# A change to a kernel

A Trainium2 kernel in raw Bass for eight cores. Each change is traced through the code before it is run; then its result is given, and at the end why.

## The inputs

From the reference program:

~~~python
kernel_name = 'mk_decoder_postln_d1_seqx_r4_c0ace6'
~~~

The reference program's inputs, by name, type and shape, before any split over the cores:

~~~text
x: float32 [4, 512, 256]
ctx_512: float32 [4, 1024, 128]
L0_attn_Wq: float32 [256, 1024]
L0_attn_Wk: float32 [256, 1024]
L0_attn_Wv: float32 [256, 1024]
L0_attn_Wo: float32 [1024, 256]
L0_attn_bo: float32 [256]
L0_xattn_Wk: float32 [256, 256]
L0_xattn_bk: float32 [256]
L0_xattn_Wq: float32 [256, 256]
L0_xattn_bq: float32 [256]
L0_xattn_Wv: float32 [256, 256]
L0_xattn_bv: float32 [256]
L0_xattn_Wck: float32 [128, 256]
L0_xattn_bck: float32 [256]
L0_xattn_Wcq: float32 [256, 256]
L0_xattn_bcq: float32 [256]
L0_xattn_Wcv: float32 [128, 256]
L0_xattn_bcv: float32 [256]
L0_xattn_Wp: float32 [256, 256]
L0_xattn_bp: float32 [256]
L0_ffn_w1: float32 [1024, 256]
L0_ffn_conv_w: float32 [1024, 1, 3]
L0_ffn_conv_b: float32 [1024]
L0_ffn_w2: float32 [256, 1024]
~~~

## The kernel

This version passes the check below. Parts that the changes do not touch are left out, as marked.

~~~python
from contextlib import ExitStack
import concourse.bass as bass
import numpy as np
from concourse import mybir
ALU = mybir.AluOpType
ACT = mybir.ActivationFunctionType
AX = mybir.AxisListType
F32 = mybir.dt.float32
F32R = mybir.dt.float32r
BF16 = mybir.dt.bfloat16
F16 = mybir.dt.float16
CORES = 8
P = 128
B, S, D = 4, 512, 256
CTX, CD = 1024, 128
H = 16
TT = S // P
KT = D // P
BANK = 512
HID = 1024
HC = HID // P
EPS = 1e-5
NEG = -1.0e30
ROUND = 12582912.0
DH1 = 64
KL, QH, QL, KH = range(4)
GRP = 4
WIDE_UNITS = [[(0, 0)], [(1, 0), (3, 384)], [(2, 0)]]
WIDE_WIDTHS = [512, 512, 256]
WIDE_ROW_UNITS = [[(3, 0, 0), (2, 1, 0), (0, 1, 384)], [(1, 2, 0)]]
WIDE_U, WIDE_R, WIDE_LAG, WIDE_RING = len(WIDE_UNITS), len(WIDE_ROW_UNITS), 2, 4
WIDE_BY_VECTOR = (0,)
WIDE_MAX_ROW = 96
EARLY = 6
TILE_STEP = P + 4
NQ = TILE_STEP + P
RUN = P + 2
TILE_COLS = [(0, P), (TILE_STEP, NQ)]
LATE = P
MASKED = NQ - LATE
OWN_TILES = [(0, 3), (1, 2)]
DH2 = 16
SCALE1, SCALE2 = DH1 ** -0.5, DH2 ** -0.5
STACK = 3 * DH2
ROWS2 = STACK + 2
V2 = 2 * DH2
BOTH = 2
PAIRS = H // BOTH
QUAD = 4
QUADS = H // QUAD
RING2 = 4
PRING = 10
LAG = 2
UNIT_STEPS = 4
GROUPS = H // GRP
AWAKE = {2: 32, 14: 4, 15: 10}
def owners(units, who):
    count, out = {}, []
    for n in range(units):
        w = who(n)
        count[w] = count.get(w, 0) + 1
        out.append((w, count[w]))
    return out
def wide_blocks(u):
    return [(j, qt, c + (qt - j) * P) for j, c in WIDE_UNITS[u] for qt in range(j, TT)]
class Step:
    def __init__(self, t, near, pair, u):
        self.t, self.near, self.pair, self.u = t, near, pair, u
        self.quad = pair // 2
        self.slot = pair % RING2
        self.set = 2 * self.quad + int(near)
        self.pieces = [(u, 0, NQ, 0), (u + 2, LATE, MASKED, NQ)] if near else [(u, 0, NQ, 0)]
        self.width = sum(w for _, _, w, _ in self.pieces)
CROSS_UNITS, NEAR_UNITS = CTX // P, 2
SINGLE_QUADS = (0, QUADS - 1)
def second_steps():
    steps = []
    for q in range(QUADS):
        pairs = (2 * q, 2 * q + 1)
        if q in SINGLE_QUADS:
            order = [(False, p, u) for p in pairs for u in range(CROSS_UNITS)]
        else:
            order = [(False, p, u) for u in range(CROSS_UNITS) for p in pairs]
        order += [(True, p, u) for u in range(NEAR_UNITS) for p in pairs]
        for near, p, u in order:
            steps.append(Step(len(steps), near, p, u))
    return steps
STEPS = second_steps()
GROUPS2 = []
# ... lines 90 to 93 left out
FIRST = [min(s.t for s in STEPS if s.near == near and s.pair in pairs) for near, pairs in GROUPS2]
GROUP_OF = {(near, p): g for g, (near, pairs) in enumerate(GROUPS2) for p in pairs}
LAST_OF, LAST_IN_SET, FIRST_IN_SET = {}, {}, {}
# ... lines 97 to 100 left out
TICKS = len(STEPS) + LAG
SLOT_ORDER = [(near, p) for near, pairs in GROUPS2 for p in pairs]
TURN_AHEAD = 6
TURN_LAG = 3
REST = 2
LATE_UNITS = [("own", 0), ("own", 1)]
FINISH = {}
def group_units(g):
    near, pairs = GROUPS2[g]
    if near:
        return ([("near_b", g, p, ab) for p in pairs for ab in range(BOTH)] + [("near_a", g, ab) for ab in range(BOTH)]
                + [("halo", g, 0), ("turn", g)])
    return ([("cross", g, p, ab, tile, half) for p in pairs for tile in range(2) for half in range(2) for ab in range(BOTH)]
            + [("halo", g, half) for half in range(2)] + [("turn", g)])
def side_schedule():
    at = {}
    def put(t, unit):
        at.setdefault(t, []).append(unit)
    units = []
    for g in range(len(GROUPS2)):
        turn = FIRST[g] - TURN_AHEAD
        *others, last = group_units(g)
        if g < 2:
            for unit in others + [last] * (g == 0):
                put(-1, unit)
            if g:
                put(turn, last)
            continue
        put(turn, last)
        units += [(unit, turn - TURN_LAG) for unit in others]
    done, owed = 0, 0.0
    for t in range(len(STEPS)):
        last = {deadline: n + 1 for n, (_, deadline) in enumerate(units)}
        owed += max([(n - done) / (deadline - t + 1) for deadline, n in last.items() if n > done], default=0.0)
        while owed > 0.5 and done < len(units):
            put(t, units[done][0])
            done, owed = done + 1, owed - 1
    assert done == len(units)
    quiet = FIRST[-1] - TURN_AHEAD + 1
    for n, unit in enumerate(LATE_UNITS):
# ... lines 141 to 150 left out
SIDE, SIDE_AT = side_schedule()
SIDE_INDEX = {unit: n for n, unit in enumerate(SIDE)}
FIRST_SIDES = SIDE_INDEX["turn", 0]
V_AT = (8, FIRST_SIDES)
SIDE_BANK = [n % 4 if n < FIRST_SIDES else n % 3 for n in range(len(SIDE))]
SIDE_BEFORE = [max((m for m in range(n) if SIDE_BANK[m] == SIDE_BANK[n]), default=None) for n in range(len(SIDE))]
JOINS = [unit for unit in SIDE if unit[0] == "join"]
JOIN_TICK = {unit: t for t in SIDE_AT for unit in SIDE_AT[t] if unit[0] == "join"}
SIDE_TICKS = max(max(SIDE_AT), TICKS + 1) + 1
SIDE_OWN = owners(len(SIDE), lambda n: "act" if SIDE[n][0] == "join" else "dve")
# ... lines 161 to 169 left out
def banks2():
    out, turn = [], 0
    for kind, *what in UNITS2:
        if kind == "cv":
            out.append(4 + what[0])
        else:
            out.append(turn % 4)
            turn += 1
    return out
BANK2 = banks2()
BEFORE2 = [max((m for m in range(n) if BANK2[m] == BANK2[n]), default=None) for n in range(len(UNITS2))]
WIDE_TURNS = {(6, 1): 0, (7, 1): 1, (10, 1): 2, (11, 1): 3, (14, 1): 4, (15, 1): 5}
STAGED = [unit for unit in UNITS2 if unit[0] in ("q", "k", "cq", "ck")]
STAGES = 4
COLS = {"q": 0, "k": 1, "cq": 2, "ck": 3}
def decoder_layer(nc, a, out):
    ctx = ExitStack()
    with ctx:
        def sb(name, shape, dt, scope=ctx):
            return scope.enter_context(nc.sbuf_tensor(name, shape, dt))
        def sem(name):
            return ctx.enter_context(nc.semaphore(name))
# ... lines 192 to 209 left out
        wscale = sb("wscale", [P, 2], F32)
        rows = sb("bias_rows", [P, 2, D], F32)
        cols = sb("bias_cols", [P, 6, KT], F32)
        convw = sb("convw", [P, HC, 3], F32)
        convb = sb("convb", [P, HC], F32)
        xs = sb("xs", [P, TT, D], F32)
        x1 = xs
        xt = sb("xt", [P, KT, S], F32)
        wroom = ExitStack()
        wq = sb("wq", [P, KT, H * DH1], F32, wroom)
        wroom.close()
        cs = sb("cs", [P, CTX // P, CD], F32)
        ct = sb("ct", [P, CTX], F32)
        x2 = sb("x2", [P, 3, D], F32)
        x1_own = x2
        stats = sb("stats", [P, TT, 6], F32)
        mv = sb("mv", [P, TT, 2], F32)
        sd = sb("sd", [P, TT], F32)
        rstd = sb("rstd", [P, TT], F32)
        am = sb("am", [P, 3], F32)
        mc = sb("mc", [P, 3], F32)
        inv = sb("inv", [P, 3], F32)
        d1 = sb("d1", [P, 3], F32)
        d2 = sb("d2", [P, 3], F32)
        wsum = sb("wsum", [P, 2], F32)
        winv = sb("winv", [P, 2], F32)
        mx = sb("mx", [P, GRP, TT], F32)
        halo_q = sb("halo_q", [P, 2 * RING2, P], F32R)
        nmx = sb("nmx", [P, GRP, 2, TT], F32R)
        nm = sb("nm", [2 * TT, GRP, P], F32R)
        rec = sb("rec", [P, 2, TT], F32)
        mx_half = sb("mx_half", [P, 2, 3, 2 * BOTH], F32)
        mx_own = sb("mx_own", [P, 3, 2 * BOTH], F32)
        mx_parts = sb("mx_parts", [P, 3, 2, 2 * BOTH], F32R)
        mx_rows = sb("mx_rows", [3 * 2 * 2 * BOTH, 2, P], F32R)
        arena = ExitStack()
        first_chunks = sb("first_chunks", [P, EARLY, 4, S], F32, arena)
        w2n = sb("w2n", [P, 2, HID], F32, arena)
        w1n = sb("w1n", [P, HC, D], F32, arena)
        del first_chunks
        arena.close()
        arena = ExitStack()
        qk = sb("qk", [P, 8, 4, S], F32R, arena)
        arena.close()
        arena = ExitStack()
        y1t = sb("y1t", [P, 8, S], F32, arena)
        arena.close()
        arena = ExitStack()
        probs = sb("probs", [P, PRING, BOTH, NQ + MASKED], F32, arena)
        wx = {n: sb(n, [P, KT, D], F32, arena) for n in ("wxq", "wxk", "wxv", "wxcq", "wxp")}
        wx["wxck"] = sb("wxck", [P, D], F32, arena)
        wx["wxcv"] = sb("wxcv", [P, D], F32, arena)
        stage = sb("stage", [P, STAGES, 2, S], F32R, arena)
        xo = sb("xo", [P, KT, NQ], F32, arena)
        xh = sb("xh", [P, KT, P], F32, arena)
        arena.close()
        arena = ExitStack()
        ht = sb("ht", [P, HC, 2 * P], F32, arena)
        hq = sb("hq", [P, HC, 2 * P], BF16, arena)
        hpad = sb("hpad", [P, 3, 2, RUN], F32, arena)
        conv = sb("conv", [P, 2, 2 * P], F32, arena)
        habs = sb("habs", [P, 2, 2 * P], F32, arena)
        hmax = sb("hmax", [P, 2 * P], F32, arena)
        xq = sb("xq", [P, 3, D], BF16, arena)
        xqt = sb("xqt", [P, KT, 2 * TILE_STEP], BF16, arena)
        diag = sb("diag", [P, 3, P], F32, arena)
        before_wxp = sb("before_wxp", [P, KT, D], F32, arena)
# ... lines 277 to 328 left out
        ps = ctx.enter_context(nc.psum_tensor("ps", [P, 4, BANK], F32))
        ps_s = ctx.enter_context(nc.psum_tensor("ps_s", [P, 2, BANK], F32))
        ps_o = ctx.enter_context(nc.psum_tensor("ps_o", [P, 2, BANK], F32))
        near_stack = nc.dram_tensor("near_stack", (KT, 3, P, NQ + S), F32).ap()
        cross_stack = nc.dram_tensor("cross_stack", (KT, 3, P, NQ + CTX), F32).ap()
# ... lines 334 to 360 left out
        side_ready, side_read = sem("side_ready"), sem("side_read")
# ... lines 362 to 374 left out
        def upper(t):
            return t.bitcast(BF16).rearrange("p (n two) -> p n two", two=2)[:, :, 1]
        def wide_head(g, i):
            return g * GRP + 2 * (i % 2) + i // 2
        def bank1(n):
            return (ps_s if n % 4 < 2 else ps_o)[:, n % 2, :]
        def bank2(n):
            return ps[:, n % 4, :]
        def out_bank(n, x):
            return ps[:, 1 if n else 2 + x, 0:D]
        def unit_bank(n):
            b = BANK2[n]
            return ps[:, b, :] if b < 4 else first_side_bank(b - 4)
        def first_side_bank(b):
            return ps_s[:, b, :] if b < 2 else ps_o[:, 3 - b, :]
        def v_dst(m):
            t = vc16 if m < 4 else v16
            at = 2 * (m if m < 4 else m - 4)
            return t[:, :, at:at + 2, 0:DH2].rearrange("p h t d -> p t h d")
        def slots_of(near):
            return slots_n if near else slots_c
        def max_row_count(g):
            return 16 * 3 * BOTH * (g // 2 + 1)
        def max_rows_of(g):
            near, pairs = GROUPS2[g]
            return slice(pairs[0] % RING2, pairs[-1] % RING2 + 1), slice(pairs[0] % 2, pairs[-1] % 2 + 1)
        def tiles_of(t):
            return t[:, 0:2 * TILE_STEP].rearrange("p (s n) -> p s n", s=2)[:, :, 0:P]
        def side_bank(n):
            return first_side_bank(SIDE_BANK[n])
        def staged_bank(m):
            return unit_bank(AT2[STAGED[m]])
        def score_bank(s):
            return ps[:, 2 * (s.t % 2):2 * (s.t % 2) + 2, :]
        @block.sync
        def _(eng):
# ... lines 411 to 428 left out
            def load_qk(s, g):
                half, c = slice(64 * (s // 2), 64 * (s // 2) + 64), 2 * g + s % 2
                for to, frm in ((qk1[0:64, s], qk[half, c, QH::2, :]), (qk1[64:128, s], qk[half, c, QL:, :])):
                    eng.dma_start(to.bitcast(F32), frm.bitcast(F32)).then_inc(loaded[s], 16)
            def load_second(s, g):
                half, c = slice(64 * (s // 2), 64 * (s // 2) + 64), 2 * g + s % 2
                eng.dma_start(qk2[0:64, s].bitcast(F32), qk[half, c, KL:QL, :].bitcast(F32))\
                   .then_inc(second_loaded[s], 16)
            def max_row(s):
                to = qk2[WIDE_MAX_ROW:WIDE_MAX_ROW + 2, s, 1, :]
                eng.dma_start(to.bitcast(F32).rearrange("r (a n) -> r a n", a=TT), nm[:, s, :].bitcast(F32))\
                   .then_inc(max_rows[s], 16)
# ... lines 441 to 470 left out
            def stack_out(m):
                which, c, half = STAGED[m]
                s = m % STAGES
                eng.wait_ge(st_lo, m + 1)
                stack = near_stack if which in ("q", "k") else cross_stack
                is_q = which in ("q", "cq")
                first, width = (0, NQ) if is_q else (NQ + half * S, S)
                parts = stack[c, :, :, first:first + width].rearrange("r p n -> p r n")
                high, low = (slice(0, 2), 2) if is_q else (slice(0, 3, 2), 1)
                eng.dma_start(parts[:, high, :], stage[:, s, 0, 0:width].bitcast(F32).unsqueeze(1).broadcast_to([P, 2, width]))\
                   .then_inc(st_out[s], 16)
                eng.dma_start(parts[:, low, :], stage[:, s, 1, 0:width].bitcast(F32)).then_inc(st_out[s], 16)
            def stacks_written(stages):
                for s in range(STAGES):
                    eng.wait_ge(st_out[s], 32 * len([m for m in range(stages) if m % STAGES == s]))
            def load_head(near, p):
                s, width = p % RING2, NQ + (S if near else CTX)
                for ab in range(BOTH):
                    c, first = divmod((BOTH * p + ab) * DH2, P)
                    stack = (near_stack if near else cross_stack)[c, :, first:first + DH2, :]
                    eng.dma_start(slots_of(near)[64 * ab:64 * ab + STACK, s, 0:width].bitcast(F32), stack)\
                       .then_inc(head_loaded[near][s], 16)
# ... lines 493 to 540 left out
        def _(eng):
            def free(owner, n, act, dve):
                if n >= 4:
                    who, count = owner[n - 4]
                    eng.wait_ge(act if who == "act" else dve, count)
            def turn(bank, src, n=4):
                for j in range(n):
                    mm = eng.transpose(bank[:, j * P:(j + 1) * P], src(j), ident[:, :])
                return mm
# ... lines 550 to 562 left out
            def turn_max(n):
                eng.wait_ge(maxed, n + 1)
                if n:
                    eng.wait_ge(max_kept, n)
                if n < 4:
                    eng.wait_ge(i_kept, (4, 4, 6, 8)[n])
                elif n - 4 < 2 * (8 - EARLY):
                    eng.wait_ge(p1_dve, 8 + 2 * EARLY + n - 3)
                elif sum(1 for head, _ in WIDE_TURNS if head + 1 < n):
                    eng.wait_ge(y1t_kept, sum(1 for head, _ in WIDE_TURNS if head + 1 < n))
                eng.transpose(ps[0:2 * TT, 3, 0:P], nmx[:, n % GRP, :, :].bitcast(F32).rearrange("p r t -> p (r t)"),
                              ident[:, :]).then_inc(max_turned, 1)
# ... lines 575 to 591 left out
            def weigh(n, u):
                s = (n * WIDE_U + u) % WIDE_RING
                h = wide_head(n // GRP, n % GRP)
                if u in WIDE_BY_VECTOR:
                    eng.wait_ge(split_v, n * len(WIDE_BY_VECTOR) + WIDE_BY_VECTOR.index(u) + 1)
                else:
                    by_pool = [x for x in range(WIDE_U) if x not in WIDE_BY_VECTOR]
                    eng.wait_ge(split_p, n * len(by_pool) + by_pool.index(u) + 1)
                if u == 0:
                    if n > 1:
# ... lines 602 to 646 left out
            def project(n, bank):
                c, which = divmod(n - 10, 2)
                w = wk if which else wq
                for kt in range(KT):
                    mm = eng.matmul(bank, w[:, kt, c * P:(c + 1) * P], xt[:, kt, :],
                                    start=(kt == 0), stop=(kt == KT - 1))
                mm.then_inc(p1, 1)
# ... lines 654 to 669 left out
            def between(n, u):
                k = 2 * n + u - 1
                if u and k < 4:
                    turn_ffn(4 + k)
                elif u == 1 and 2 <= n < 2 + 2 * (8 - EARLY):
                    eng.wait_ge(max_kept, n + 2)
                    project(N1 + n - 2, ps[:, 3, :])
                elif (n, u) in WIDE_TURNS:
                    c = WIDE_TURNS[n, u]
                    eng.wait_ge(stored, 4 * (c // 2) + 4)
                    eng.wait_ge(max_kept, min(n + 2, H))
                    turn(ps[:, 3, :], lambda t: y1[:, t, c * P:(c + 1) * P]).then_inc(y_turned, 1)
            def score_unit(t):
                n, u = divmod(t, WIDE_U)
                score(n, u)
                if u == 0 and n + 2 < H:
                    row_unit(n + 2, 1)
                between(n, u)
                if u == 2 and n + 3 < H:
                    row_unit(n + 3, 0)
                if u == 2 and n + 2 < H:
                    turn_max(n + 2)
            for t in range(WIDE_LAG):
# ... lines 693 to 697 left out
            def unit2(n):
                kind, *what = UNITS2[n]
                if BEFORE2[n] is not None:
                    who, count = own2[BEFORE2[n]]
                    eng.wait_ge(p2_act if who == "act" else p2_dve, count)
                product2(kind, what, unit_bank(n)).then_inc(p2, 1)
            def product2(kind, what, bank):
                if kind == "ct":
                    if what[0] == 0:
                        eng.wait_ge(row_read, H * WIDE_R)
                        eng.wait_ge(max_kept, H)
                        eng.wait_ge(y1t_kept, len(WIDE_TURNS))
                        eng.wait_ge(c_in, 16)
                    mm = turn(bank, lambda t: cs[:, 4 * what[0] + t, :])
                elif kind == "y":
                    eng.wait_ge(stored, H)
                    mm = turn(bank, lambda t: y1[:, t, what[0] * P:(what[0] + 1) * P])
                elif kind == "out":
                    if what[0] == 0:
# ... lines 717 to 741 left out
                elif kind == "xt":
                    mm = turn(bank, lambda t: x1[:, t, what[0] * P:(what[0] + 1) * P])
                elif kind in ("cq", "k", "q"):
                    emptied(("xt", 1) if kind == "k" else ("xo", 1))
# ... lines 746 to 752 left out
                        for kt in range(KT):
                            mm = eng.matmul(bank[:, t * D:(t + 1) * D], xt[:, kt, at * P:(at + 1) * P],
                                            wx["wxv"][:, kt, :], start=(kt == 0), stop=(kt == KT - 1))
                elif what[0] == 0:
                    for x, (c0, c1) in enumerate(TILE_COLS):
                        for kt in range(KT):
                            mm = eng.transpose(bank[:, x * D + kt * P:x * D + (kt + 1) * P], xo[:, kt, c0:c1], ident[:, :])
                else:
                    eng.wait_ge(halo_spread, KT)
                    for kt in range(KT):
                        mm = eng.transpose(bank[:, kt * P:(kt + 1) * P], xh[:, kt, :], ident[:, :])
                return mm
            def emptied(unit):
                who, count = own2[AT2[unit]]
                eng.wait_ge(p2_act if who == "act" else p2_dve, count)
            for n in range(AT2["v", 4]):
                unit2(n)
            def head_rows(near, p, ab, n):
                return slots_of(near)[64 * ab:64 * ab + n, p % RING2, :]
            def keys(j, n=P):
                return slice(NQ + j * P, NQ + j * P + n)
            def side(n):
                kind, *what = SIDE[n]
                bank = side_bank(n)
                if SIDE_BEFORE[n] is not None:
                    who, count = SIDE_OWN[SIDE_BEFORE[n]]
                    eng.wait_ge(join_kept if who == "act" else side_read, count)
                if SIDE[n] in LATE_UNITS:
                    product2(kind, what, bank).then_inc(side_ready, 1)
                    return
                if kind in ("turn", "join"):
                    if kind == "turn":
                        eng.wait_ge(own_maxed, what[0] + 1)
                        mm = eng.transpose(bank[0:12 * BOTH, 0:P], mx_parts[:].bitcast(F32).rearrange("p t r n -> p (t r n)"),
                                           ident[:, :])
                    else:
                        near, c, half = what
                        which = 2 * (2 * c + half) + int(near)
                        eng.wait_ge(sums_kept, which + 1)
                        mm = eng.matmul(bank[:, 0:NQ], join[:, half, :], sums[:, which, :], start=True, stop=True)
                    mm.then_inc(side_ready, 1)
                    return
                g = what[0]
                near, pairs = GROUPS2[g]
                def head_in(p):
                    eng.wait_ge(head_loaded[near][p % RING2], 16 * BOTH * (p // RING2 + 1))
                def masked(dst, mask, j0):
                    for x in range(dst.shape[1] // P):
                        mm = eng.matmul(dst[:, x * P:(x + 1) * P], mask(j0 + x), identb[:, :], start=False, stop=True,
                                        skip_group_check=True)
                    return mm
                if kind == "cross":
                    p, ab, tile, half = what[1:]
                    c0, c1 = TILE_COLS[tile]
                    head_in(p)
                    head = head_rows(near, p, ab, STACK)
                    mm = eng.matmul(bank, head[:, c0:c1], head[:, keys(half * TT, S)], start=True, stop=True)
                elif kind == "near_b":
                    p, ab = what[1:]
                    c0, c1 = TILE_COLS[1]
                    head_in(p)
                    head = head_rows(near, p, ab, STACK)
                    eng.matmul(bank, head[:, c0:c1], head[:, keys(0, S)], start=True, stop=True)
                    mm = masked(bank[:, 2 * P:4 * P], lambda j: own_mask[:, j, c0 - LATE:c1 - LATE], 2)
                elif kind == "near_a":
                    ab = what[1]
                    c0, c1 = TILE_COLS[0]
                    for x, p in enumerate(pairs):
                        head = head_rows(near, p, ab, STACK)
                        eng.matmul(bank[:, 2 * P * x:2 * P * (x + 1)], head[:, c0:c1], head[:, keys(0, 2 * P)],
                                   start=(x == 0), stop=True, skip_group_check=True)
                    for x in range(BOTH):
                        mm = masked(bank[:, 2 * P * x:2 * P * (x + 1)], lambda j: own_mask[:, j, c0:c1], 0)
                else:
                    half = what[1]
                    eng.wait_ge(halo_set, BOTH * (SLOT_ORDER.index((near, pairs[-1])) + 1))
                    for p in pairs:
                        mm = eng.matmul(bank, halo_q[:, RING2 * int(near) + p % RING2, :],
# ... lines 831 to 835 left out
            def sides(t):
                for unit in SIDE_AT.get(t, []):
                    side(SIDE_INDEX[unit])
            def own_score(s):
# ... lines 840 to 844 left out
                bank = score_bank(s)
                heads = [head_rows(s.near, s.pair, ab, ROWS2) for ab in range(BOTH)]
                for j, q0, w, c in s.pieces:
                    for ab in range(BOTH):
                        mm = eng.matmul(bank[:, ab, c:c + w], heads[ab][:, keys(j)], heads[ab][:, q0:q0 + w],
                                        start=(c == 0), stop=True, skip_group_check=True)
                if s.near:
                    for ab in range(BOTH):
                        for j, q0, w, c in s.pieces:
                            mm = eng.matmul(bank[:, ab, c:c + MASKED], identb[:, :], own_mask[:, j, :], start=False,
                                            stop=True, skip_group_check=True)
                mm.then_inc(own_scored, 1)
            def own_weigh(k):
                steps = STEPS[UNIT_STEPS * k:UNIT_STEPS * (k + 1)]
                eng.wait_ge(own_exped, steps[-1].t + 1)
                if steps[0].t == FIRST_IN_SET[steps[0].set] and steps[0].set > 0:
                    eng.wait_ge(sums_kept, steps[0].set)
                order = [(s, x, ab) for s in steps for x in range(len(s.pieces)) for ab in range(BOTH)]
                if steps[0].quad not in SINGLE_QUADS or steps[0].near:
                    order.sort(key=lambda one: (one[0].u, one[1]))
                for s, x, ab in order:
                    j, q0, w, c = s.pieces[x]
                    strip = 2 * (s.pair % 2) + ab
                    v = (v16 if s.near else vc16)[:, BOTH * s.pair + ab, j, :]
                    first = s.u == 0 and x == 0
                    last = s.u == (NEAR_UNITS if s.near else CROSS_UNITS) - 1 and x == len(s.pieces) - 1
                    mm = eng.matmul(ps_o[V2 * strip:V2 * strip + V2, 0, q0:q0 + w], v,
                                    probs[:, s.t % PRING, ab, c:c + w], start=first, stop=last, skip_group_check=True)
                mm.then_inc(own_summed, 1)
            def keep_awake(n, bank):
                for _ in range(n):
                    eng.matmul(bank, identb[:, :], w1t[:, 0, 0:BANK], start=True, stop=True)
# ... lines 877 to 880 left out
            for n, unit in enumerate(SIDE_AT[-1]):
# ... lines 882 to 885 left out
                side(n)
                if unit[0:2] == ("turn", 0):
                    emptied(("q", 1, 0))
                    emptied(("xt", 1))
# ... lines 890 to 892 left out
            for tick in range(TICKS):
                if tick < len(STEPS):
                    own_score(STEPS[tick])
                sides(tick)
                k, late = divmod(tick - LAG + 1, UNIT_STEPS)
                if late == 0 and k > 0:
                    own_weigh(k - 1)
            for tick in range(TICKS, SIDE_TICKS):
                sides(tick)
            def project(n, c):
                for x in range(2 if n == 0 else 1):
                    lhs = yt_halo[:, c, :] if n else yt[:, c, TILE_COLS[x][0]:TILE_COLS[x][1]]
                    mm = eng.matmul(out_bank(n, x), lhs, wx["wxp"][:, c, :], start=(c == 0), stop=(c == KT - 1))
                return mm
            eng.wait_ge(own_exped, len(STEPS))
            eng.wait_ge(y_done, 2)
            for n in range(2):
# ... lines 910 to 948 left out
            def table_for(func):
                eng.activation(unused[:, :], eps[:, :], func)
            def norm_sd(n, tiles):
                eng.wait_ge(ln_var, n)
                eng.activation(sd[:, 0:tiles], mv[:, 0:tiles, 1], ACT.Sqrt, bias=eps[:, 0:1]).then_inc(ln_sd, 1)
# ... lines 954 to 956 left out
            def v_part(v, at, src, done):
                t, half = divmod(v, 2)
                eng.activation(v64[:, 8 * half:8 * half + 8, t, at:at + 64], src.rearrange("p (h d) -> p h d", d=64),
                               ACT.Copy).then_inc(done, 1)
# ... lines 961 to 967 left out
            def keep_ffn(n):
                eng.wait_ge(i_turned, n + 1)
                src = ps[:, 3, :].bitcast(BF16)[:, 0:BANK]
                if n < 4:
                    dst = w1t[:, n // 2, 512 * (n % 2):512 * (n % 2) + 512]
                else:
                    dst = w2t[:, 2 * (n - 4):2 * (n - 4) + 2, :].rearrange("p c n -> p (c n)")
                eng.activation(dst, src, ACT.Copy).then_inc(i_kept, 1)
            def qk_high(n, bank):
                eng.wait_ge(p1, 11 + n)
                c, which = divmod(n, 2)
                eng.activation(qk[:, c, KH if which else QH, :], bank, ACT.Copy).then_inc(qk_hi, 1)
# ... lines 980 to 1000 left out
            def stage_hi(m):
                which, c, half = STAGED[m]
                w = NQ if which in ("q", "cq") else S
                eng.wait_ge(p2, AT2[STAGED[m]] + 1)
                if m >= STAGES:
                    eng.wait_ge(st_out[m % STAGES], 32 * (m // STAGES))
                eng.activation(stage[:, m % STAGES, 0, 0:w], staged_bank(m)[:, 0:w], ACT.Identity,
                               bias=cols[:, COLS[which], c:c + 1]).then_inc(st_hi, 1)
            def copy2(unit, dst, w):
                n = AT2[unit]
                eng.wait_ge(p2, n + 1)
                eng.activation(dst, unit_bank(n)[:, 0:w], ACT.Copy).then_inc(p2_act, 1)
# ... lines 1013 to 1026 left out
            def keep_sums(which):
                eng.wait_ge(own_summed, LAST_IN_SET[which] // UNIT_STEPS + 1)
                eng.activation(sums[:, which, :], ps_o[:, 0, 0:NQ], ACT.Copy).then_inc(sums_kept, 1)
            def keep_join(n):
                near, c, half = JOINS[n][1:]
                now, others = slice(64 * half, 64 * half + 64), slice(64 - 64 * half, P - 64 * half)
                bank = side_bank(SIDE_INDEX[JOINS[n]])
                eng.wait_ge(side_ready, SIDE_INDEX[JOINS[n]] + 1)
                if c > 0 and half == 0:
                    eng.wait_ge(y_done, 2 * (c - 1) + int(near) + 1)
                eng.activation(rec_own[now, int(near), :], bank[others, 0:NQ], ACT.Copy)
                eng.activation(y_near[now, :] if near else yt[now, c, :], bank[now, 0:NQ], ACT.Copy).then_inc(join_kept, 1)
# ... lines 1039 to 1057 left out
            def natural(dst, src):
                eng.activation(tiles_of(dst), src[:, 0:2 * P].rearrange("p (s n) -> p s n", s=2), ACT.Copy)
                return eng.activation(dst[:, P:P + 4], src[:, 2 * P:3 * P:32], ACT.Copy)
# ... lines 1061 to 1069 left out
            def runs_of(t):
                return t.rearrange("p (s n) -> p s n", s=2)
            def silu(c):
                eng.wait_ge(conved, c + 1)
                eng.activation(ht[:, c, :], conv[:, c % 2, :], ACT.Silu).then_inc(silued, 1)
                eng.wait_ge(silued, c + 1)
                if c > 1:
                    eng.wait_ge(largest_in, c - 1)
                eng.activation(habs[:, c % 2, :], ht[:, c, :], ACT.Abs).then_inc(absed, 1)
# ... lines 1079 to 1091 left out
        def _(eng):
# ... lines 1093 to 1108 left out
            def keep_max(n):
                eng.wait_ge(max_turned, n + 1)
                eng.tensor_copy(nm[:, n % GRP, :], ps[0:2 * TT, 3, 0:P]).then_inc(max_kept, 1)
            def split(n, u):
                t = n * WIDE_U + u
                w, s = WIDE_WIDTHS[u], t % WIDE_RING
                eng.wait_ge(exped, t + 1)
                eng.tensor_tensor(pl_wide[:, s, 0:w], p_wide[:, s, 0:w], upper(p_wide[:, s, 0:w]), ALU.subtract)\
                   .then_inc(split_v, 1)
            def store(n):
                eng.wait_ge(summed, (n + 1) * WIDE_U)
                o = ps_o[:, n % 2, 0:TT * 65].rearrange("p (t c) -> p t c", c=65)
                eng.reciprocal(rec[:, n % 2, :], o[:, :, 64])
                eng.drain()
                h = wide_head(n // GRP, n % GRP)
                eng.tensor_tensor(y1[:, :, h * DH1:(h + 1) * DH1], o[:, :, 0:DH1],
                                  rec[:, n % 2, :].unsqueeze(2).broadcast_to([P, TT, DH1]), ALU.mult)\
                   .then_inc(stored, 1)
            def unit(t):
                n, u = divmod(t, WIDE_U)
                if u in WIDE_BY_VECTOR:
                    split(n, u)
                if u == 1 and 2 <= n < 2 + 2 * (8 - EARLY):
                    qk_low(2 * EARLY + n - 2, ps[:, 3, :])
                if u == 0 and n + 2 < H:
                    row_max(n + 2, 1)
                if u == 2 and n + 3 < H:
                    row_max(n + 3, 0)
                if u == 2 and n + 2 < H:
                    keep_max(n + 2)
            def norm(x, tiles, nth):
# ... lines 1140 to 1148 left out
                for t in range(tiles):
                    op = eng.tensor_scalar(x[:, t, :], x[:, t, :], mv[:, t, 0:1], rstd[:, t:t + 1],
                                           ALU.subtract, ALU.mult)
                return op
            def scales(src, tiles, n, out_scale):
                eng.tensor_scalar(mc[:, 0:tiles], src, 1e-5, 1.0 / 127.0, ALU.max, ALU.mult)
                eng.drain()
                eng.reciprocal(inv[:, 0:tiles], mc[:, 0:tiles])
                eng.tensor_scalar(out_scale[:, 0:tiles], mc[:, 0:tiles], wscale[:, n:n + 1], None, ALU.mult)
                eng.drain()
            for v in range(8):
# ... lines 1160 to 1168 left out
                eng.tensor_tensor(r1[:, v % 2, :].rearrange("p (h d) -> p h d", d=64),
                                  bank1(v + 2).rearrange("p (h d) -> p h d", d=64),
                                  v64[:, 8 * half:8 * half + 8, t, 0:64], ALU.subtract).then_inc(p1_dve, 1)
            eng.wait_ge(i_total, 1)
            eng.tensor_scalar(wscale[:, :], ps[:, 3, 0:2], 1.0 / (HID * D), 1e-5, ALU.mult, ALU.max)
            eng.drain()
            eng.reciprocal(winv[:, :], wscale[:, :])
            eng.drain()
            def quantise(n, step):
                w, q = ((w1n, w1q), (w2n, w2q))[n]
                if step == 0:
                    eng.tensor_scalar(w[:], w[:], winv[:, n:n + 1], ROUND, ALU.mult, ALU.add)
                elif step == 1:
                    eng.tensor_scalar(w[:], w[:], ROUND + 1, ROUND - 1, ALU.min, ALU.max)
                else:
                    eng.tensor_scalar(q[:], w[:], ROUND, None, ALU.subtract).then_inc(i_wq, 1)
                eng.drain()
            def qk_low(n, bank):
                eng.wait_ge(qk_hi, n + 1)
                c, which = divmod(n, 2)
                eng.tensor_tensor(qk[:, c, KL if which else QL, :], bank,
                                  qk[:, c, KH if which else QH, :].bitcast(F32), ALU.subtract).then_inc(p1_dve, 1)
            for n in range(2 * EARLY):
                qk_low(n, bank1(n + 10))
# ... lines 1193 to 1208 left out
            def full(unit):
                n = AT2[unit]
                eng.wait_ge(p2, n + 1)
                return unit_bank(n)
            def stage_lo(m):
                which, c, half = STAGED[m]
                w = NQ if which in ("q", "cq") else S
                eng.wait_ge(st_hi, m + 1)
                eng.scalar_tensor_tensor(out=stage[:, m % STAGES, 1, 0:w], in0=staged_bank(m)[:, 0:w],
                                         scalar=cols[:, COLS[which], c:c + 1],
                                         in1=stage[:, m % STAGES, 0, 0:w].bitcast(F32), op0=ALU.add, op1=ALU.subtract)\
                   .then_inc(p2_dve, 1)
                eng.drain().then_inc(st_lo, 1)
            def v_keep(m):
                unit = ("cv" if m < 4 else "v", m)
                eng.tensor_copy(v_dst(m), full(unit).rearrange("p (t h d) -> p t h d", t=2, d=DH2)).then_inc(p2_dve, 1)
            bank = full(("y", 7))
            eng.tensor_copy(y1t[:, 7, :], bank).then_inc(p2_dve, 1)
            eng.tensor_tensor(cols[:, 4, :], cols[:, 4, :], cols[:, 5, :], ALU.add)
            for m in range(2):
                stage_lo(m)
            eng.wait_ge(x_bo, 1)
            for n in range(2):
                bank = full(("out", n))
                eng.tensor_tensor(x1[:, 2 * n:2 * n + 2, :], bank.rearrange("p (t d) -> p t d", t=2),
                                  xs[:, 2 * n:2 * n + 2, :], ALU.add).then_inc(p2_dve, 1)
            eng.drain()
            norm(x1, TT, 1).then_inc(x1_done, 1)
            for m in (2, 3):
                stage_lo(m)
            for m in range(2):
                v_keep(m)
            stage_lo(4)
            v_keep(2)
            stage_lo(5)
            v_keep(3)
            for m in (6, 7, 8):
                stage_lo(m)
            def finish_maxima(g):
                halves = mx_half[:, 0], mx_half[:, 0 if GROUPS2[g][0] else 1]
                eng.drain()
                eng.tensor_tensor(mx_own[:], *halves, ALU.max)
                eng.tensor_tensor(mx_parts[:, :, 0, :], *halves, ALU.max)
                eng.drain()
                eng.tensor_tensor(mx_parts[:, :, 1, :], mx_own[:], mx_parts[:, :, 0, :].bitcast(F32), ALU.subtract)\
                   .then_inc(own_maxed, 1)
            def side(n):
                kind, *what = SIDE[n]
                bank = side_bank(n)
                if kind == "join":
                    return
                eng.wait_ge(side_ready, n + 1)
                if kind == "cross":
                    g, p, ab, tile, half = what
                    at = 2 * (p % 2) + tile
                    op = eng.tensor_reduce(mx_half[:, half, ab, at:at + 1], bank, AX.X, ALU.max)
                elif kind == "own":
                    t0, t1 = ((0, 2), (2, 3))[what[0]]
                    op = eng.tensor_tensor(x1_own[:, t0:t1, :], bank[:, 0:(t1 - t0) * D].rearrange("p (t d) -> p t d", d=D),
                                           rows[:, 1, :].unsqueeze(1).broadcast_to([P, t1 - t0, D]), ALU.add)
                elif kind == "near_b":
                    g, p, ab = what
                    at = 2 * (p % 2) + 1
                    op = eng.tensor_reduce(mx_half[:, 0, ab, at:at + 1], bank, AX.X, ALU.max)
                elif kind == "near_a":
                    op = eng.tensor_reduce(mx_half[:, 0, what[1], 0::2], bank.rearrange("p (x n) -> p x n", x=BOTH),
                                           AX.X, ALU.max)
                elif kind == "halo":
                    op = eng.tensor_reduce(mx_half[:, what[1], 2, 0:1], bank, AX.X, ALU.max)
                elif kind == "turn":
                    g = what[0]
                    if g > 1:
                        eng.wait_ge(own_max_rows[g % 2], max_row_count(g - 2))
                    op = eng.tensor_copy(mx_rows[:, g % 2, :], bank[0:12 * BOTH, 0:P])
                    op.then_inc(own_max_kept, 1)
                    op = eng.drain()
                op.then_inc(side_read, 1)
                if n + 1 < len(SIDE) and SIDE[n + 1][0] == "turn":
                    finish_maxima(SIDE[n + 1][1])
            def finish(near, c):
                rec = rec_own[:, int(near), :]
                eng.wait_ge(join_kept, JOINS.index(("join", near, c, 1)) + 1)
                eng.reciprocal(rec, rec)
                eng.drain()
                if not near:
                    eng.tensor_tensor(yt[:, c, :], yt[:, c, :], rec, ALU.mult).then_inc(y_done, 1)
                    return
                eng.tensor_tensor(y_near[:], y_near[:], rec, ALU.mult)
                eng.drain()
                eng.scalar_tensor_tensor(out=yt[:, c, :], in0=y_near[:], scalar=cols[:, 4, c:c + 1], in1=yt[:, c, :],
                                         op0=ALU.add, op1=ALU.add)
                eng.drain()
                eng.tensor_copy(yt_halo[:, c, :].rearrange("p (x n) -> p x n", x=4),
                                yt[:, c, P:P + 4].unsqueeze(2).broadcast_to([P, 4, 32])).then_inc(y_done, 1)
            def sides(t):
                for one in SIDE_AT.get(t, []):
                    side(SIDE_INDEX[one])
                for what in FINISH.get(t, []):
                    finish(*what)
            for n, unit in enumerate(SIDE_AT[-1]):
                if n == V_AT[0]:
                    stage_lo(9)
                side(n)
                if unit == ("turn", 0):
                    for m in (4, 5):
                        v_keep(m)
            for tick in range(SIDE_TICKS):
                sides(tick)
            for n, (t0, t1) in ((0, (0, 2)), (1, (2, 3))):
                eng.wait_ge(p3, n + 1)
                src = ps[:, 1:2, 0:D] if n else ps[:, 2:4, 0:D]
                eng.tensor_tensor(x2[:, t0:t1, :], src, x1_own[:, t0:t1, :], ALU.add).then_inc(p3_dve, 1)
            eng.drain()
            norm(x2, 3, 2)
            eng.drain()
            eng.tensor_reduce(am[:, :], x2[:], AX.X, ALU.max, apply_absolute_value=True)
            eng.drain()
            scales(am[:, :], 3, 0, d1)
# ... lines 1327 to 1329 left out
            eng.drain()
            eng.tensor_scalar(tq[:], tq[:], ROUND + 127, ROUND - 128, ALU.min, ALU.max)
            eng.drain()
            eng.tensor_scalar(xq[:], tq[:], ROUND, None, ALU.subtract).then_inc(xq_done, 1)
            def scale(c):
                eng.wait_ge(p3, 6 + c)
                eng.tensor_tensor(hpad[:, c % 3, :, 1:1 + P], tiles_of(bank2(c + 5)), tiles_of(tokscale[:, :]), ALU.mult)
                eng.tensor_tensor(hpad[:, c % 3, :, 0:RUN:RUN - 1],
                                  bank2(c + 5)[:, P:P + 4].rearrange("p (s n) -> p s n", s=2),
                                  tokscale[:, P:P + 4].rearrange("p (s n) -> p s n", s=2), ALU.mult).then_inc(p3_dve, 1)
            def tap(c, n):
                part = conv[:, c % 2, :].rearrange("p (s n) -> p s n", s=2)
                return eng.scalar_tensor_tensor(out=part, in0=hpad[:, c % 3, :, n:n + P], scalar=convw[:, c, n:n + 1],
                                                in1=part, op0=ALU.mult, op1=ALU.add)
            def largest(c):
                eng.wait_ge(absed, c + 1)
                if c:
                    eng.tensor_tensor(hmax[:, :], hmax[:, :], habs[:, c % 2, :], ALU.max).then_inc(largest_in, 1)
                else:
                    eng.tensor_copy(hmax[:, :], habs[:, 0, :]).then_inc(largest_in, 1)
# ... lines 1350 to 1362 left out
            eng.wait_ge(p3, 14)
            eng.tensor_reduce(am[:, 0:2], bank2(13)[:, 0:2 * P].rearrange("p (t n) -> p t n", t=2), AX.X, ALU.max)\
               .then_inc(p3_dve, 1)
            eng.drain()
# ... lines 1367 to 1371 left out
            for part in range(2):
# ... lines 1373 to 1380 left out
                eng.drain()
                eng.tensor_scalar(hq[:, 4 * part:4 * part + 4, :], h, ROUND - 128, ROUND, ALU.max, ALU.subtract)\
                   .then_inc(hq_done, 1)
            eng.wait_ge(p3, 16)
# ... lines 1385 to 1392 left out
        def _(eng):
# ... lines 1394 to 1406 left out
            for v in range(8):
                eng.wait_ge(v_b, v + 1)
                t, half = divmod(v, 2)
                eng.tensor_tensor(v64[:, 8 * half:8 * half + 8, t, 129:193],
                                  r1[:, v % 2, :].rearrange("p (h d) -> p h d", d=64),
                                  v64[:, 8 * half:8 * half + 8, t, 65:129], ALU.subtract).then_inc(v_c, 1)
                if v == 0:
                    eng.memset(v64[:, :, :, 64:65], 1.0)
# ... lines 1415 to 1446 left out
            for near, p in SLOT_ORDER:
                s, g = p % RING2, GROUP_OF[near, p]
                eng.wait_ge(head_loaded[near][s], 16 * BOTH * (p // RING2 + 1))
                if p >= RING2:
                    before = GROUP_OF[near, p - RING2]
                    eng.wait_ge(side_ready, SIDE_INDEX["halo", before, 0 if near else 1] + 1)
                for ab in range(BOTH):
                    eng.drain()
# ... lines 1455 to 1461 left out
SETUP_LOADS = 15
POOL_CHUNKS = 3
SHAPES = {
# ... lines 1465 to 1473 left out
def build_program():
    nc = bass.Bass("TRN2", target_bir_lowering=False)
    aps = {n: nc.dram_tensor(f"in_{n}", shape, F32, kind="ExternalInput").ap() for n, shape in SHAPES.items()}
    out = nc.dram_tensor("out_y", (2 * P, D), F32, kind="ExternalOutput").ap()
    decoder_layer(nc, aps, out)
    return nc
def constants(half):
    first, second = (range(tile * P, (tile + 1) * P) for tile in OWN_TILES[half])
    halo = [first[0] - 1, first[-1] + 1, second[0] - 1, second[-1] + 1]
# ... lines 1483 to 1487 left out
    def masks(key, token):
        return NEG if 0 <= token < key else 0.0
# ... lines 1490 to 1513 left out
    for core in range(CORES):
# ... lines 1515 to 1519 left out
    for core in range(CORES):
# ... lines 1521 to 1525 left out
~~~

## The check

Each version is built for the chip and then run in the instruction-level simulator with its race detector on. The run must end, and the outputs must be finite and agree with the reference within bounds. A version can fail by a data race, a semaphore race, a deadlock, NaN or inf, wrong values, a read of memory that it has not written, or a refusal by the build. The simulator fills memory that was never written with NaN and refuses most reads of bytes that still belong to an earlier tile.

## Change 1, to the kernel above

~~~diff
--- before.py
+++ after.py
@@ -240,7 +240,7 @@
         rec = sb("rec", [P, 2, TT], F32)
         mx_half = sb("mx_half", [P, 2, 3, 2 * BOTH], F32)
         mx_own = sb("mx_own", [P, 3, 2 * BOTH], F32)
-        mx_parts = sb("mx_parts", [P, 3, 2, 2 * BOTH], F32R)
+        mx_parts = sb("mx_parts", [P, 2, 3, 2, 2 * BOTH], F32R)
         mx_rows = sb("mx_rows", [3 * 2 * 2 * BOTH, 2, P], F32R)
         arena = ExitStack()
         first_chunks = sb("first_chunks", [P, EARLY, 4, S], F32, arena)
@@ -783,7 +783,7 @@
                 if kind in ("turn", "join"):
                     if kind == "turn":
                         eng.wait_ge(own_maxed, what[0] + 1)
-                        mm = eng.transpose(bank[0:12 * BOTH, 0:P], mx_parts[:].bitcast(F32).rearrange("p t r n -> p (t r n)"),
+                        mm = eng.transpose(bank[0:12 * BOTH, 0:P], mx_parts[:, what[0] % 2].bitcast(F32).rearrange("p t r n -> p (t r n)"),
                                            ident[:, :])
                     else:
                         near, c, half = what
@@ -1248,9 +1248,10 @@
                 halves = mx_half[:, 0], mx_half[:, 0 if GROUPS2[g][0] else 1]
                 eng.drain()
                 eng.tensor_tensor(mx_own[:], *halves, ALU.max)
-                eng.tensor_tensor(mx_parts[:, :, 0, :], *halves, ALU.max)
+                parts = mx_parts[:, g % 2]
+                eng.tensor_tensor(parts[:, :, 0, :], *halves, ALU.max)
                 eng.drain()
-                eng.tensor_tensor(mx_parts[:, :, 1, :], mx_own[:], mx_parts[:, :, 0, :].bitcast(F32), ALU.subtract)\
+                eng.tensor_tensor(parts[:, :, 1, :], mx_own[:], parts[:, :, 0, :].bitcast(F32), ALU.subtract)\
                    .then_inc(own_maxed, 1)
             def side(n):
                 kind, *what = SIDE[n]
@@ -1283,8 +1284,8 @@
                     op.then_inc(own_max_kept, 1)
                     op = eng.drain()
                 op.then_inc(side_read, 1)
-                if n + 1 < len(SIDE) and SIDE[n + 1][0] == "turn":
-                    finish_maxima(SIDE[n + 1][1])
+                if kind == "halo" and what[1] == (0 if GROUPS2[what[0]][0] else 1):
+                    finish_maxima(what[0])
             def finish(near, c):
                 rec = rec_own[:, int(near), :]
                 eng.wait_ge(join_kept, JOINS.index(("join", near, c, 1)) + 1)
~~~

### Trace

1. The hunks in order, without judgement.
- Hunk 1: `mx_parts` goes from `[P, 3, 2, 2 * BOTH]` to `[P, 2, 3, 2, 2 * BOTH]`, F32R. Per partition that is 24 words (96 bytes) becoming 48 words (192 bytes).
- Hunk 2: the tensor engine's "turn" transpose reads `mx_parts[:, what[0] % 2]` into a side bank, still behind `own_maxed`.
- Hunk 3: `finish_maxima(g)` writes `parts = mx_parts[:, g % 2]`. `mx_own` stays single.
- Hunk 4: the call leaves the place "next side is a turn" and goes to "this side is the group's last halo". It touches `mx_half`, `mx_own`, `mx_parts` and the time of the `own_maxed` increment.

2. Shapes and legality. `mx_parts[:, k]` has dims P, 3, 2, 4. Its rearrange to `p (t r n)` gives 24 contiguous words, and `bank[0:12 * BOTH, 0:P]` has 24 partitions, which matches. `parts[:, :, 0, :]` is [P, 3, 4], the same as `mx_half[:, 0]`. The slices begin at partition 0 and at word 0 or 24, so they are element aligned. Both inputs of each vector operation start in the same quadrant. The F32R write and the bitcast read keep their dtypes. The growth is 96 bytes per partition; the whole total cannot be formed, since some allocations are left out.

3. Does each group call `finish_maxima` exactly once? `group_units(g)` gives a near group one halo, `("halo", g, 0)`, and the new test asks for `what[1] == 0`. A cross group has halos 0 and 1, in that order, and the test asks for 1. So there is one call per group, at the last of its "others". No maximum unit of the group comes after it: near_b, near_a, cross and halo 0 are all earlier in the list, and only the turn follows. The maxima are complete at the call.

4. Can a turn wait for a count that never comes or belongs to another group? The wait is `eng.wait_ge(own_maxed, what[0] + 1)`. For groups 0 and 1 the others are put at tick -1; turn 0 follows group 0's others, and turn 1 goes to `FIRST[1] - TURN_AHEAD`. For g >= 2 every other unit has deadline `turn - TURN_LAG`, and `units` is consumed in group order. Halos therefore come in group order, so increment number g + 1 is group g's, and it is issued before the vector engine reaches `side_ready` for turn g. `finish_maxima` itself waits for no other engine. No cycle arises from the move.

5. Is the half of `mx_parts` free when it is overwritten? The write for g needs the transpose of g - 2 to be finished. If turn(g - 2) lies before group g's last halo in SIDE, the vector engine has passed `eng.wait_ge(side_ready, n + 1)` for that turn, and the increment is attached to the transpose. The question is thus whether the halo can run two turns ahead.

6. The lines that fill `GROUPS2` and part of `side_schedule` are left out. The step order and the one-or-two-pair handling fit ten groups: cross (0), cross (1), near (0,1), cross (2,3), near, cross (4,5), near, cross (6), cross (7), near. This is a consistency reading, not a printed fact. FIRST would then be 0, 8, 16, 20, 36, 40, 56, 60, 68, 76, and the turns from group 1 on would fall at 2, 10, 14, 30, 34, 50, 54, 62, 70.

7. The printed loop with those numbers. The "others" counts from group 2 are 7, 18, 7, 18, 7, 10, 10, 7, so the cumulative counts are 7, 25, 32, 50, 57, 67, 77, 84, with deadlines 7, 11, 27, 31, 47, 51, 59, 67.
- First trips: at t = 0 the greatest ratio is 25/12 = 2.08, so two units go out. Two more follow at each of t = 1, 2 and 3, so unit 7, group 2's halo, falls at t = 3. Turn 0 was at -1, so half 0 is free.
- Group 3's last halo comes by t = 11; turn 1 was at t = 2, so half 1 is free.
- Middle: after t = 11 the rate is about 25/20 = 1.25, and group 4's halo falls near t = 17, after turn 2 at 10. Group 5's is near 31, after turn 3 at 14. Group 6's, at a rate near 0.96, is near 39, after turn 4 at 30.
- Last: group 7's is near 49 against turn 5 at 34; group 8's near 59 against turn 6 at 50; group 9's near 67 against turn 7 at 54.

Every overwrite has its reader behind it. The narrowest gap is group 2's, four ticks after turn 0.

8. Was the second half needed? Group 3's halo (t near 11) is before turn 3 (14), and group 2's (t = 3) is before turn 2 (10). Group 3's finish could come close to the transpose of group 2, which reads half 0, while group 3 writes half 1. The two do not overlap.

9. `mx_half` at the new place. `finish_maxima` starts with `eng.drain()`, so the halo's `tensor_reduce` has landed before the reads. The next group's reduces come after the second drain, which follows both maximum reads, so they cannot overwrite a value still being read. The former call, after up to four group 2 near units at t = 0 and 1, could see a mixture for group 1; a softmax tolerates such a shift if exponents stay in range. The new call sees the group's own values for its pairs.

10. Columns a single-pair group does not write: for group 0 `mx_half` columns 2 and 3, and the halo row beyond column 0, are read by both the old and the new call at the same point, directly after group 0's last halo and before turn 0. Their initial writer is in left-out lines, and the moved call for group 0 makes no earlier read. Group 1's call moves ahead of later writes, but it still follows group 0's identical full-tensor read, so no byte becomes unwritten.

11. `mx_own` is single. It is written in `finish_maxima`, drained, then read by the subtraction. The next call begins with its own drain before writing it again. Within a call the two maxima write different tensors, and the drain before the subtraction covers both. The last write carries `own_maxed`, and everything before it was drained, so the transpose sees both r = 0 and r = 1 words.

12. `mx_rows` and its DMAs: the copy still waits for `own_max_rows[g % 2]` at `max_row_count(g - 2)`, and `own_max_kept` rises at each turn as before. PSUM bank release is unaffected: `side_read` is incremented before the moved call, and that call does not touch PSUM.

13. Weighing. No fault was found. The riskiest new access is the write to `mx_parts[:, g % 2]` while the transpose of g - 2 might read it; the vector engine's `side_ready` wait in turn(g - 2) closes it, with the order worked out in step 7. What remains is the reconstructed group list and the unseen space total. The forecast is that the version ends cleanly with values in bounds.

Verdict before the run: it passes the check (chance of passing: 92 in 100).

### Result

The version passed the check. It also gave the right result on a Trainium2 chip.

## Why change 1 passed

A near version failed with a data race:

~~~text
RaceCondition: Single-core race (core 0)
WRITE(mx_parts) without proper synchronization with prior op READ(mx_parts) which is PE instruction #1800, but this WRITE is only synchronized with PE instructions through #1789.
Prior Instruction I-2727 :  PE Matmult out=[dt.float32@ps_s_set+512:[[1024, 24], [1, 128]]] in=[dt.float32@ident_set:[[128, 128], [1, 128]], dt.float32@mx_parts_set:[[24, 128], [1, 24]]] start_tensor_calc=True stop_tensor_calc=True is_transpose=True tile_size=(128, 32) tile_position=(0, 0)  update:S[side_ready]++1
[cut]
~~~

From that version to this one:

~~~diff
--- before.py
+++ after.py
@@ -241,5 +241,5 @@
         mx_half = sb("mx_half", [P, 2, 3, 2 * BOTH], F32)
         mx_own = sb("mx_own", [P, 3, 2 * BOTH], F32)
-        mx_parts = sb("mx_parts", [P, 3, 2, 2 * BOTH], F32R)
+        mx_parts = sb("mx_parts", [P, 2, 3, 2, 2 * BOTH], F32R)
         mx_rows = sb("mx_rows", [3 * 2 * 2 * BOTH, 2, P], F32R)
         arena = ExitStack()
@@ -784,5 +784,5 @@
                     if kind == "turn":
                         eng.wait_ge(own_maxed, what[0] + 1)
-                        mm = eng.transpose(bank[0:12 * BOTH, 0:P], mx_parts[:].bitcast(F32).rearrange("p t r n -> p (t r n)"),
+                        mm = eng.transpose(bank[0:12 * BOTH, 0:P], mx_parts[:, what[0] % 2].bitcast(F32).rearrange("p t r n -> p (t r n)"),
                                            ident[:, :])
                     else:
@@ -1249,7 +1249,8 @@
                 eng.drain()
                 eng.tensor_tensor(mx_own[:], *halves, ALU.max)
-                eng.tensor_tensor(mx_parts[:, :, 0, :], *halves, ALU.max)
+                parts = mx_parts[:, g % 2]
+                eng.tensor_tensor(parts[:, :, 0, :], *halves, ALU.max)
                 eng.drain()
-                eng.tensor_tensor(mx_parts[:, :, 1, :], mx_own[:], mx_parts[:, :, 0, :].bitcast(F32), ALU.subtract)\
+                eng.tensor_tensor(parts[:, :, 1, :], mx_own[:], parts[:, :, 0, :].bitcast(F32), ALU.subtract)\
                    .then_inc(own_maxed, 1)
             def side(n):
~~~

The weak point is the time at which `mx_parts` is rewritten. The call now follows a group's last halo, so it can come before the previous group's turn. Rebuilding the groups from `second_steps` (their filling lines are left out), group 7's last halo falls at tick 48 or 49, while turn 6 is at `FIRST[6] - TURN_AHEAD` = 56 - 6 = 50.

In the near version both groups use one `mx_parts`. Vector can write group 7's maxima before PE transposes group 6's, because `own_maxed` orders only write before read. The message shows this kind of pair: a WRITE with no wait behind a "READ(mx_parts)" by a PE transpose that updates `side_ready`. It does not name the group, so the pair 7 and 6 is likely.

Here `parts = mx_parts[:, g % 2]` sends group 7 to half 1 and leaves half 0 to turn 6. The last reader of half 1 is turn 5, at tick 34. Vector passed `eng.wait_ge(side_ready, n + 1)` for it before reaching group 7's halo, and that count comes from the transpose itself. The same holds for every g against g - 2; the tightest distance is group 2 at tick 3 after turn 0 at -1. The rule comes from the message and the code: a rewrite by another engine must follow a wait for its reader's completion.

The trace in hindsight. The forecast was right. Steps 5 and 7 decided it, and their counts 7, 25, 32, 50, 57, 67, 77, 84 and turn ticks recount correctly.

Step 8 missed the pair that needs the second half. It offers "Group 3's finish could come close to the transpose of group 2", but turn 2 (10) already precedes that finish (11), so even one buffer is ordered there. The exposed pair is group 7 (48 or 49) before turn 6 (50), although step 7 had both numbers.

Steps 6 and 7 rested on rebuilt group lists, and step 10 on an unseen initial writer of the unused columns. The result settles the space doubt and the unwritten-bytes doubt for the tested inputs.

To carry over. When a producer call is moved earlier over a shared buffer, list for each group the tick of the write and the tick of the previous reads; with two halves, check that the write of g follows a wait on the reader of g - 2.
